# A change to a kernel

A Trainium2 kernel in Tile. Each change is traced through the code before it is run; then its result is given, and at the end why.

## The inputs

From the reference program:

~~~python
kernel_name = 'mk_perceiver_d2_seqx_r2_e4c3b0'
~~~

The reference program's inputs, by name, type and shape:

~~~text
x: float32 [1, 512, 512]
ctx_1024: float32 [1, 8192, 512]
mask_BxS2_bk0: bool [1, 8192]
mask_Bx1xSxS2_ik1: int32 [1, 1, 512, 8192]
L0_xattn_Wq: float32 [512, 512]
L0_xattn_bq: float32 [512]
L0_xattn_Wkv: float32 [1024, 512]
L0_xattn_bkv: float32 [1024]
L0_xattn_qn_w: float32 [32]
L0_xattn_qn_b: float32 [32]
L0_xattn_kn_w: float32 [32]
L0_xattn_kn_b: float32 [32]
L0_xattn_Wo: float32 [512, 512]
L0_xattn_bo: float32 [512]
L0_attn_w_qkv: float32 [512, 1536]
L0_attn_b_qkv: float32 [1536]
L0_attn_w_out: float32 [512, 512]
L0_attn_b_out: float32 [512]
L0_ffn_router: float32 [512, 8]
L0_ffn_W1: float32 [8, 512, 2048]
L0_ffn_W2: float32 [8, 2048, 512]
L1_xattn_Wq: float32 [512, 512]
L1_xattn_bq: float32 [512]
L1_xattn_Wk: float32 [512, 512]
L1_xattn_bk: float32 [512]
L1_xattn_Wv: float32 [512, 512]
L1_xattn_bv: float32 [512]
L1_xattn_Wo: float32 [512, 512]
L1_xattn_bo: float32 [512]
L1_attn_cantor_coords: float32 [1024]
L1_attn_Wq: float32 [512, 512]
L1_attn_Wk: float32 [512, 512]
L1_attn_Wv: float32 [512, 512]
L1_attn_Wo: float32 [512, 512]
L1_attn_bo: float32 [512]
L1_ffn_Wg: float32 [512, 8]
L1_ffn_W1: float32 [8, 512, 1024]
L1_ffn_W2: float32 [8, 1024, 512]
~~~

## The kernel

This version passes the check below. Parts that the changes do not touch are left out, as marked.

~~~python
import math
from contextlib import ExitStack
from types import SimpleNamespace
import concourse.bass as bass
import concourse.tile as tile
from concourse import mybir
from concourse._compat import with_exitstack
from concourse.masks import make_identity
F32 = mybir.dt.float32
BF16 = mybir.dt.bfloat16
F8 = mybir.dt.float8e4
I32 = mybir.dt.int32
# ... lines 13 to 16 left out
PSUM = bass.MemoryType.PSUM
P = 128
S = 512
D = 512
H = 16
HD = 32
# ... lines 23 to 25 left out
NG = 4
GH = 4
# ... lines 28 to 40 left out
SLOTS = 15
# ... lines 42 to 56 left out
):
# ... lines 58 to 87 left out
    with tile_pool(name="begins", bufs=1) as tmp, tile_pool(name="beginsps", bufs=1, space=PSUM) as tps:
# ... lines 89 to 113 left out
    earlier = const.tile([P, E, E], F32, name="earlier")
# ... lines 115 to 150 left out
    def load(pool, src, shape, tag, bufs=1):
# ... lines 152 to 154 left out
    def power(v):
        nc.scalar.activation(v, v, AF.Ln)
        nc.scalar.activation(v, v, AF.Exp, scale=-0.5)
        return v
    def inverse(to, src):
        nc.scalar.activation(to, src, AF.Ln)
        nc.scalar.activation(to, to, AF.Exp, scale=-1.0)
# ... lines 162 to 165 left out
    def layernorm_t(pool, psum, tag, xnT, off, order=range(NT), after=None):
        xn = pool.tile([P, NT, D], F32, name="xn", tag="xn", bufs=1)
        behind = None
        for i, t in enumerate(order):
            st = stats.pop(t, None)
# ... lines 171 to 188 left out
            if after is not None:
                if behind is not None:
                    after(behind, xn)
                behind = t
        if after is not None:
            after(behind, xn)
# ... lines 195 to 248 left out
    def q_transposed(pool, psum, qn, p):
# ... lines 250 to 256 left out
        qT = pool.tile([P, S], F32, name="qT", tag="qT", bufs=2)
        nc.scalar.copy(qT, tp)
        return qT
    def subtract_max(psum, m, qn, p):
        tp = psum.tile([P, 2, S], F32, name="mtp", tag="sc")
# ... lines 262 to 298 left out
    def attend_group(pool, psum, pacc, qn, kts, keys, values, mask, o_nat):
        def scores(qT, p, kt, w):
            ps = psum.tile([P, 2, S], F32, name="sc", tag="sc")
            m = mask(kt)
            for j in range(2):
                k = keys(kt, p, j)
                r = HR * j
                nc.tensor.matmul(
                    ps[:, j, 0:w], lhsT=k, rhs=qT[r : r + k.shape[0], 0:w],
# ... lines 308 to 313 left out
        def maxima(p, hooks):
            qT = q_transposed(pool, psum, qn, p)
            m = pool.tile([P, 2, S], F32, name="mx", tag="mx", bufs=2)
            for i, (kt, w) in enumerate(kts):
                ps = scores(qT, p, kt, w)
# ... lines 319 to 325 left out
        def weighted(qT, p, hooks):
            acc = pacc.tile([P, S], F32, name="acc", tag="acc")
            def values_of(i, pT):
                kt, w = kts[i]
                for j in range(2):
                    nc.tensor.matmul(
                        acc[HR * j : HR * j + HD + 1, 0:w], lhsT=values(kt, 2 * p + j),
                        rhs=pT[:, j, 0:w], start=(i == 0), stop=(i == len(kts) - 1),
                    )
            last = None
            for i, (kt, w) in enumerate(kts):
                ps = scores(qT, p, kt, w)
                pT = pool.tile([P, 2, S], F32, name="pT", tag="pT", bufs=2)
                nc.scalar.activation(pT[:, :, 0:w], ps[:, :, 0:w], AF.Exp)
                if last is not None:
                    values_of(i - 1, last)
                last = pT
# ... lines 343 to 350 left out
        at = min(4, len(kts) - 1)
        m0 = maxima(0, {})
        m1 = maxima(1, {at: lambda: shifted(m0, 0)})
        weighted(qT2[0], 0, {at: lambda: shifted(m1, 1)})
        weighted(qT2[1], 1, {})
    def key_projection(psum, tag, wk, src, off, n, bias, dst):
        ps = psum.tile([P, 2, n], F32, name="kps", tag=tag)
# ... lines 358 to 366 left out
        ps = psum.tile([P, n, P], F32, name="vps", tag=tag)
# ... lines 368 to 384 left out
    def cross_attention0():
        with ExitStack() as st:
# ... lines 387 to 389 left out
            pacc = st.enter_context(tile_pool(name="c0acc", bufs=1, space=PSUM))
# ... lines 391 to 414 left out
            for g in range(NG):
# ... lines 416 to 420 left out
                for i in range(NCHUNK // 2):
                    ps = psum.tile([P, n, 2 * P], F32, name="kvps", tag="sc")
# ... lines 423 to 470 left out
    def cross_attention1():
        with ExitStack() as st:
# ... lines 473 to 475 left out
            pacc = st.enter_context(tile_pool(name="c1acc", bufs=1, space=PSUM))
# ... lines 477 to 488 left out
            mp = st.enter_context(tile_pool(name="c1m", bufs=2))
            masked = mp.tile([P, NKT, S], F8, name="masked", tag="masked", bufs=1)
            for g in range(NG):
# ... lines 492 to 495 left out
                for i in range(NCHUNK):
                    if g == 0:
                        for k in range(i * TPC, (i + 1) * TPC):
                            mi = mp.tile([P, S], I32, name="mi", tag="mi")
                            nc.gpsimd.dma_start(out=mi, in_=a["mask"][:, k])
                            nc.vector.tensor_scalar(
                                masked[:, k, :], mi, 1.0, None, ALU.is_equal, saturate=False
# ... lines 503 to 516 left out
                attend_group(
# ... lines 518 to 520 left out
                    lambda k: (slice(0, S), masked[:, k, :]), o_nat,
                )
                finish_group(pool, psum, o_nat, wo)
    def tile_list(tmp, psum, counts, bad, tag, out):
# ... lines 525 to 533 left out
        ps = psum.tile([n, 1], F32, name="plc", tag=tag)
        nc.tensor.matmul(ps, lhsT=tri, rhs=some, start=True, stop=True)
# ... lines 536 to 538 left out
        taken = tmp.tile([n, SLOTS], F32, name="taken", tag="taken")
        nc.vector.tensor_scalar(taken, steps[0:n, 0:SLOTS], place, some, ALU.is_equal, ALU.mult)
        yield
        ps = psum.tile([1, SLOTS + 1], F32, name="row", tag=tag)
        nc.tensor.matmul(ps[:, 0:SLOTS], lhsT=begins, rhs=taken, start=True, stop=True)
        nc.tensor.matmul(ps[:, SLOTS : SLOTS + 1], lhsT=ones[0:n, 0:1], rhs=some, start=True, stop=True)
        across = psum.tile([SLOTS, P], F32, name="krp", tag=tag)
        nc.tensor.matmul(across, lhsT=taken, rhs=rows, start=True, stop=True)
# ... lines 547 to 550 left out
        row = tmp.tile([1, SLOTS + 1], F32, name="row", tag="row")
        nc.vector.tensor_copy(row, ps)
        engine = nc.vector if bad is None else nc.gpsimd
# ... lines 554 to 562 left out
    class Banks:
        def __init__(self, st, name):
            self.st, self.name, self.held = st, name, None
            self.again()
        def again(self, bufs=4):
            if self.held is not None:
                self.held.close()
            self.held = self.st.enter_context(ExitStack())
            self.pool = self.held.enter_context(tile_pool(name=self.name, bufs=bufs, space=PSUM))
            return self.pool
    def key_mask(pool, krow):
        t = pool.tile([P, SLOTS * P], BF16, name="kmask", tag="kmask", bufs=1)
# ... lines 575 to 582 left out
    def ctx_slots(pool, irow, bufs=4):
        slots = []
        step = CH // P
        _, index = nc.values_load_multi_w_load_instructions(
# ... lines 587 to 598 left out
    def in_quads(pool, psum, pacc, qT, wo, bv, late, splits=None):
        splits = splits or nc.vector
        count = [0]
        k = SimpleNamespace(ones32=ones[:, 0:HD], most={}, shifts={}, sums={}, o={}, d={}, bufs={"s": 3, "m": 3}, pairs=0, rowwise=False, negs={})
        k.pool, k.tags = psum, "sm"
        def tile_s(shape=(P, S), name="sc", dtype=F32):
            count[0] += 1
            tag = k.tags[count[0] % len(k.tags)]
            return k.pool.tile(list(shape), dtype, name=name, tag=tag, bufs=k.bufs[tag])
        def tile_pair(name):
            if not k.pairs:
                both = [tile_s(name=name) for _ in range(2)]
                return both, None
            t = k.pool.tile([P, 2, S], F32, name=name, tag="w", bufs=k.pairs)
            return [t[:, i, :] for i in range(2)], t
        def subtract(g, h, ps, w=S, start=False, stop=True):
            r = slice(HD * h, HD * h + 3)
            nc.tensor.matmul(ps, lhsT=ones16[r, :], rhs=k.shifts[g][r, 0:w], start=start, stop=stop)
        def shift_of(g):
            neg = k.negs.pop(g, None) or pool.tile([P, GH, NT], F32, name="neg", tag="neg")
# ... lines 619 to 621 left out
            def part(i):
                for h in (2 * i, 2 * i + 1):
                    tp = tile_s(name="mtp")
# ... lines 625 to 634 left out
                    to = mparts[g % 2][:, :, :, i].rearrange("p t h -> p h t")
                    splits.tensor_copy(to, rest)
                    if i < 2:
                        left = pool.tile([P, GH, NT], F32, name=f"left{i}", tag=f"left{i}")
                        splits.tensor_tensor(left, rest, to, ALU.subtract)
                        rest = left
            def rows():
                tb = tile_s((P, S), "stp", BF16)
                for t in range(NT):
                    nc.tensor.transpose(
                        tb[:, t * P : (t + 1) * P], mparts[g % 2][:, t].rearrange("p h r -> p (h r)"), ident16
                    )
                k.shifts[g] = pool.tile([P, S], BF16, name="shift", tag="shift", bufs=NG)
                nc.vector.tensor_copy(k.shifts[g], tb)
            if k.rowwise:
                return [split if k.rowwise == "whole" else top, rows]
            return [lambda: part(0), lambda: (part(1), split()), rows]
        def begin(g):
            k.sums[g] = [pacc.tile([P, S], F32, name=name, tag=name) for name in ("acc", "den")]
        def divided(g, r, d, acc, den):
            inverse(d[:, r], den)
            nc.vector.tensor_tensor(k.o[g][:, r], acc, d[:, r], ALU.mult)
            if bv is not None:
                nc.scalar.activation(k.o[g][:, r], k.o[g][:, r], AF.Identity, bias=bv[:, g : g + 1])
        def finish_part(g, r, acc, den):
            if g not in k.o:
                k.o[g] = late().tile([P, S], F32, name="o", tag="o", bufs=2)
            divided(g, r, late().tile([P, S], F32, name="d", tag="d", bufs=1), acc, den)
        def finish(g, pieces=1):
            if pieces > 1:
                for i in range(pieces):
                    r = slice(i * S // pieces, (i + 1) * S // pieces)
                    finish_part(g, r, k.sums[g][0][:, r], k.sums[g][1][:, r])
                return
            k.o[g] = late().tile([P, S], F32, name="o", tag="o", bufs=2)
            nc.scalar.copy(k.o[g], k.sums[g][0])
            k.d[g] = late().tile([P, S], F32, name="d", tag="d", bufs=1)
            nc.scalar.activation(k.d[g], k.sums[g][1], AF.Ln)
        def quotient(g):
            nc.scalar.activation(k.d[g], k.d[g], AF.Exp, scale=-1.0)
            nc.gpsimd.tensor_tensor(k.o[g], k.o[g], k.d[g], ALU.mult)
            if bv is not None:
                nc.scalar.activation(k.o[g], k.o[g], AF.Identity, bias=bv[:, g : g + 1])
        def outputs(g, tiles):
            both = [(t, ps) for i in range(0, len(tiles), 2) for t, ps in zip(tiles[i : i + 2], tile_pair("ops")[0])]
            if g == NG - 1:
                for t, ps in both:
                    nc.tensor.matmul(ps, lhsT=ident, rhs=x[:, t, :], start=True, stop=False)
            for t, ps in both:
                nc.tensor.matmul(
                    ps, lhsT=k.o[g][:, t * P : (t + 1) * P], rhs=wo()[:, g, :], start=(g < NG - 1), stop=True
                )
                if g == NG - 1:
                    x_from(t, ps)
                else:
                    nc.vector.tensor_tensor(x[:, t, :], x[:, t, :], ps, ALU.add)
        k.tile_s, k.tile_pair, k.subtract, k.shift_of = tile_s, tile_pair, subtract, shift_of
        k.begin, k.finish, k.finish_part, k.outputs, k.quotient = begin, finish, finish_part, outputs, quotient
        return k
    def in_order(order, steps, k):
        shifts = {}
        for step in order.split():
            name, *n = step[0], *[int(v) for v in step[1:].split(".") if v]
            if name == "S":
                g, i = n
                if i == 0:
                    shifts[g] = k.shift_of(g)
                shifts[g][i]()
            elif name == "D":
                k.quotient(*n)
            elif name == "O":
                k.outputs(n[0], range(2 * n[1], 2 * n[1] + 2))
            else:
                steps[name](*n)
    def attend_slots(pool, banks, pacc, kT, vN, qT, krow, wo, bv, late, keys, settle, values, unit, more, early, aside, beside, extra, plan, tail, phase=None):
        k = in_quads(pool, banks.pool, pacc, qT, wo, bv, late, nc.gpsimd)
        k.bufs["s"] = 4
        k.rowwise = True
        tops = k.tops = [pool.tile([P, GH, NT, 6], F32, name=f"tops{i}", tag=f"tops{i}", bufs=1) for i in range(2)]
        for t in tops:
            nc.gpsimd.memset(t, -BIG)
        tile_s, subtract, shift_of = k.tile_s, k.subtract, k.shift_of
        n = SLOTS
        def score(g, i, h, ps, stop):
            nc.tensor.matmul(
                ps, lhsT=kT[HD * h : HD * (h + 1), g, i * P : (i + 1) * P], rhs=qT[HD * h : HD * (h + 1), g, :],
                start=True, stop=stop,
            )
        whole = n * P // S
        rest = n * P - whole * S
        part = S - rest
        units = [[(t, c * S, S, c)] for c in range(whole) for t in range(NT)]
        units += [
            [(t, whole * S, rest, whole), (NT - 1, whole * S + t * part, part, whole + t)] for t in range(NT - 1)
        ]
        assert len(units) == n and (NT - 1) * part == rest
        def compare(g, i, h, ps):
            at = 0
            for t, lo, w, _ in units[i]:
                nc.tensor.matmul(
                    ps[:, at : at + w], lhsT=qT[HD * h : HD * (h + 1), g, t * P : (t + 1) * P],
                    rhs=kT[HD * h : HD * (h + 1), g, lo : lo + w], start=True, stop=True,
                )
                at += w
        def take(g, i, h, ps):
            at = 0
            for t, lo, w, to in units[i]:
                masked = pool.tile([P, S], F32, name="masked", tag="masked", bufs=2)
                nc.vector.tensor_tensor_reduce(
                    masked[:, 0:w], ps[:, at : at + w], krow[:, lo : lo + w], 1.0, -BIG, ALU.add, ALU.max,
                    accum_out=tops[g % 2][:, h, t, to : to + 1],
                )
                at += w
        def maxima(g, i):
            tiles = [tile_s() for _ in range(GH)]
            for h in range(GH):
                compare(g, i, h, tiles[h])
            for h in range(GH):
                take(g, i, h, tiles[h])
        made = [min(2, max(0, early - 2 * c)) for c in range(PAIRS)]
        todo = list(range(early, n))
        def keep(make, s):
            make(s)
            made[s // 2] += 1
            if made[s // 2] == 4:
                more()
        coming = [iter(range(n)), iter(range(n))]
        def compares(which):
            for c in which:
                if c in "01":
                    maxima(int(c), next(coming[int(c)]))
        value = lambda: keep(values, todo.pop(0))
        if phase is not None:
            phase(lambda s: keep(keys, s), value, compares)
        for s, which in enumerate(plan.split() if phase is None else ()):
            keep(keys, s)
            compares(which)
            if s == 3:
                aside()
            beside()
        for step in tail.split():
            for c in step:
                if c in "01":
                    compares(c)
                elif c == "s":
                    settle(n - 1)
                elif c == "a":
                    steps = shift_of(0)
                    steps[0]()
                elif c == "b":
                    steps[1]()
                else:
                    value()
            beside()
        assert not todo and next(coming[0], None) is None
        lead = next(coming[1])
        kmask = key_mask(pool, krow)
        def divide_banks(pairs):
            k.pairs, k.tags = pairs, "m"
            k.bufs["m"] = 7 - 2 * pairs
            k.pool = banks.again(k.bufs["m"])
        def without(g, i, h, ps):
            r = slice(HD * h, HD * h + 4)
            nc.tensor.matmul(
                ps, lhsT=kmask[r, i * P : (i + 1) * P], rhs=k.shifts[g][r, :], start=False, stop=True
            )
        divide_banks(2)
        fillers = list(enumerate(extra, 2))
        parts, dens = {g: [] for g in range(NG)}, {}
        behind = []
        def accumulate(lag, halves=(0, 1)):
            if len(behind) < lag:
                return
            g, i, pT = behind[0]
            r = slice(halves[0] * S // 2, (halves[-1] + 1) * S // 2)
            if i == 0 and halves[0] == 0:
                k.sums[g] = pacc.tile([P, S], F32, name="acc", tag="acc")
            for h in range(GH):
                nc.tensor.matmul(
                    k.sums[g][HD * h : HD * (h + 1), r],
                    lhsT=vN[:, i, g * P + HD * h : g * P + HD * (h + 1)],
                    rhs=pT[:, h, r], start=(i == 0 and halves[0] == 0), stop=(i == n - 1 and halves[-1] == 1),
                )
            if halves[-1] == 0:
                return
            behind.pop(0)
            if i == n - 1 and g < NG - 1:
                k.o[g] = late().tile([P, S], F32, name="o", tag="o", bufs=2)
                nc.scalar.copy(k.o[g], k.sums[g])
        def add_up(g, i, pT):
            engine = nc.gpsimd if g < NG - 1 else nc.vector
            if i % 4 == 0 or g == NG - 1 and i >= (n - 1) // 4 * 4:
                parts[g].append(pT)
                return
            to = parts[g][-1]
            if i % 4 == 1:
                to = late().tile([P, GH, S], F32, name="four", tag="four", bufs=5)
            engine.tensor_tensor(to, parts[g][-1], pT, ALU.add)
            parts[g][-1] = to
        def denominators(g, which, end):
            for j in which:
                if j == 0:
                    dens[g] = k.tile_s(name="den")
                for h in range(GH):
                    nc.tensor.matmul(
                        dens[g][HD * h : HD * (h + 1), :], lhsT=k.ones32, rhs=parts[g][j][:, h, :],
                        start=(j == 0), stop=(j == end - 1),
                    )
            if g < NG - 1:
                d = late().tile([P, S], F32, name="d", tag="d", bufs=1)
                nc.scalar.activation(d, dens[g], AF.Ln)
                dens[g] = d
        def divide(g):
            nc.scalar.activation(dens[g], dens[g], AF.Exp, scale=-1.0)
            nc.gpsimd.tensor_tensor(k.o[g], k.o[g], dens[g], ALU.mult)
            nc.gpsimd.tensor_scalar(k.o[g], k.o[g], bv[:, g : g + 1], None, ALU.add)
        def exp(pT, j, both):
            nc.scalar.activation(pT[:, 2 * j : 2 * j + 2, :], both, AF.Exp)
        for at in range(NG * n):
            g, i = divmod(at, n)
# ... lines 855 to 873 stand in the diff
            else:
                if k.pairs == 2:
                    divide_banks(3)
                w = [k.tile_pair("sc") for _ in range(2)]
                for h in range(GH):
                    score(g, i, h, w[h // 2][0][h % 2], False)
                for h in range(GH):
                    without(g, i, h, w[h // 2][0][h % 2])
                for j in range(2):
                    exp(pT, j, w[j][1])
                accumulate(2)
            add_up(g, i, pT)
            if i == n - 1 and g < NG - 1:
                fillers.extend((
                    (at + 3, lambda g=g: denominators(g, range(len(parts[g])), len(parts[g]))),
                    (at + 4, lambda g=g: divide(g)),
                    (at + (13 if g == NG - 2 else 10), lambda g=g: k.outputs(g, (0, 1))),
                    (at + (14 if g == NG - 2 else 11), lambda g=g: k.outputs(g, (2, 3))),
                ))
            behind.append((g, i, pT))
            fillers.sort(key=lambda f: f[0])
            if fillers and fillers[0][0] <= at:
                fillers.pop(0)[1]()
            if g == NG - 1 and i >= n - 2:
                lone = n - (n - 1) // 4 * 4
                whole = (n - 1) // 4
                end = whole + lone
                denominators(g, range(0, whole - 1) if i == n - 2 else range(whole - 1, end - 2), end)
        accumulate(1)
        denominators(NG - 1, range(end - 2, end), end)
        accumulate(1)
        for _, f in fillers:
            f()
        for i in range(2):
            r = slice(i * S // 2, (i + 1) * S // 2)
            k.finish_part(NG - 1, r, k.sums[NG - 1][:, r], dens[NG - 1][:, r])
        k.outputs(NG - 1, range(NT))
    def columns(pool, vector, tag):
        t = pool.tile([P, NG], F32, name=tag, tag=tag, bufs=1)
        nc.gpsimd.dma_start(out=t, in_=vector.rearrange("(g p) -> p g", p=P))
        return t
    biases = {}
    def columns_of(name):
        bq = columns(const, a[f"{name}_bq"], f"{name}_bq")
        nc.gpsimd.tensor_scalar(bq, bq, SCALE, None, ALU.mult)
        bk = padded_columns(const, a[f"{name}_bkT"], f"{name}_bk")
        biases[name] = bq, bk, columns(const, a[f"{name}_bv"], f"{name}_bv")
    def centre(pool, w):
        w = w.rearrange("p c (h d) -> p c h d", d=HD)
        shape = [P, w.shape[1], w.shape[2]]
        m = pool.tile(shape, F32, name="wm", tag=f"wm{shape[1]}_{shape[2]}")
        nc.vector.tensor_reduce(m, w, AX.X, ALU.add)
        nc.vector.tensor_scalar(m, m, 1.0 / HD, None, ALU.mult)
        nc.vector.tensor_tensor(w, w, m.unsqueeze(3).to_broadcast(shape + [HD]), ALU.subtract)
    def cross_slots0():
        with ExitStack() as st:
            pool = st.enter_context(tile_pool(name="f0", bufs=2))
            pacc = st.enter_context(tile_pool(name="f0acc", bufs=1, space=PSUM))
            banks = Banks(st, "f0ps")
            psum = banks.pool
            qT = pool.tile([P, NG, S], F32, name="qTf", tag="qTf", bufs=1)
            kT = pool.tile([P, NG, SLOTS * P], F32, name="kTf", tag="kTf", bufs=1)
            vN = pool.tile([P, SLOTS, D], F32, name="vNf", tag="vNf", bufs=1)
            kv = ExitStack()
            kvp = kv.enter_context(tile_pool(name="f0k", bufs=2))
            qp = kv.enter_context(tile_pool(name="f0q", bufs=2))
            wq = load(qp, a["L0_xattn_WqT"], [P, NC, D], "wq")
            wkv = kvp.tile([P, NG, NC, 2 * P], F32, name="wkvf", tag="wkvf", bufs=1)
            for g in range(NG):
                nc.scalar.dma_start(out=wkv[:, g], in_=a["L0_xattn_WkvT"][:, g])
            bq = bcast(qp, "L0_xattn_bq", D)
            bk = kvp.tile([P, D], F32, name="bkf", tag="bkf", bufs=1)
            nc.sync.dma_start(out=bk, in_=a["L0_xattn_bkv"][0:D].partition_broadcast(P))
            rows = qp.tile([4, GH, HD], F32, name="nrows", tag="nrows", bufs=1)
            for i, name in enumerate(("qn_w", "qn_b", "kn_w", "kn_b")):
                nc.gpsimd.dma_start(
                    out=rows[i : i + 1], in_=a[f"L0_xattn_{name}"].partition_broadcast(GH).unsqueeze(0)
                )
            bv = columns(pool, a["L0_xattn_bkv"][D : 2 * D], "bvC")
            bo = qp.tile([P, D], F32, name="boF", tag="boF", bufs=1)
            counts = qp.tile([P, NKT], F32, name="cnt0", tag="cnt", bufs=1)
            nc.vector.tensor_copy(counts, c8)
            found = []
            for _ in tile_list(qp, psum, counts, None, "s", found):
                pass
            irow, listed, krow_d = found
            slots, more = ctx_slots(kvp, irow, 5)
            for _ in range(4):
                more()
# ... lines 963 to 996 left out
            def turned(t):
# ... lines 998 to 1000 left out
                nc.scalar.activation(
                    qT[:, :, t * P : (t + 1) * P], tp, AF.Identity, scale=qs[:, 0:1], bias=qs[:, 1:2]
# ... lines 1003 to 1024 left out
            def settle(s):
# ... lines 1026 to 1028 left out
                nc.scalar.activation(
                    kT[:, :, s * P : (s + 1) * P], tp, AF.Identity, scale=nw[:, 2:3], bias=nw[:, 3:4]
# ... lines 1031 to 1039 left out
            def scanned():
                for _ in range(32 * (scan.at + 1) // SCANS - 32 * scan.at // SCANS):
                    scan.step(kvp)
                scan.at += 1
# ... lines 1044 to 1075 left out
            def listing():
                if not scan.steps:
                    scan.steps = scan.finish(late(), banks.pool, "m")
                next(scan.steps, None)
            def late():
                if not over:
                    kv.close()
                    over["pool"] = st.enter_context(tile_pool(name="f0w", bufs=2))
                    over["wo"] = load(over["pool"], a["L0_xattn_WoT"], [P, NG, D], "wof")
                return over["pool"]
            attend_slots(
                pool, banks, pacc, kT, vN, qT, krow, lambda: over["wo"], bv, late, keys, settle, values, unit,
# ... lines 1088 to 1097 left out
    def cross_slots1(irow, krow_d, vN):
        with ExitStack() as st:
            pool = st.enter_context(tile_pool(name="f1", bufs=2))
            pacc = st.enter_context(tile_pool(name="f1acc", bufs=1, space=PSUM))
            banks = Banks(st, "f1ps")
            psum = banks.pool
            qT = pool.tile([P, NG, S], F32, name="qTf", tag="qTf", bufs=1)
            kT = pool.tile([P, NG, SLOTS * P], F32, name="kTf", tag="kTf", bufs=1)
# ... lines 1106 to 1121 left out
            for g in range(NG):
# ... lines 1123 to 1128 left out
                nc.scalar.activation(qT[:, g, :], ps, AF.Identity, scale=SCALE, bias=bq[:, g : g + 1])
            def keys(s):
# ... lines 1131 to 1141 left out
                for j, g in enumerate(groups):
                    nc.scalar.activation(
                        kT[:, g, first : first + m * P], ps[:, j].rearrange("p m k -> p (m k)"), AF.Identity,
# ... lines 1145 to 1156 left out
            def late():
                if not over:
                    kv.close()
                    over["pool"] = st.enter_context(tile_pool(name="f1w", bufs=2))
                    over["wo"] = load(over["pool"], a["L1_xattn_WoT"], [P, NG, D], "wof")
                return over["pool"]
            attend_slots(
                pool, banks, pacc, kT, vN, qT, krow, lambda: over["wo"], bv, late, keys, lambda s: None, values, lambda s: None,
                more, AHEAD, lambda: add_bias(bo), lambda: None, [], PLAN1, LATE1,
            )
    class MaskScan:
        def __init__(self, pieces):
# ... lines 1169 to 1171 left out
            self.i = self.at = 0
            self.steps = None
        def step(self, pool):
# ... lines 1175 to 1177 left out
            mi = pool.tile([P, n, S], I32, name="mi8", tag="mi8", bufs=3)
            tc.keep_in_program_order(nc.sync.dma_start(out=mi, in_=a["mask"][:, i * n : (i + 1) * n]))
            to = slice(i * n, (i + 1) * n)
            tc.keep_in_program_order(nc.gpsimd.tensor_scalar(self.first[:, to], mi[:, :, 0], -1.0, None, ALU.mult))
            for j in range(n):
                c = slice(i * n + j, i * n + j + 1)
                square = pool.tile([P, S], F32, name="square", tag="square", bufs=1)
                tc.keep_in_program_order(
                    nc.scalar.activation(
                        square, mi[:, j, :], AF.Square, bias=self.first[:, c], accum_out=self.spread[:, c]
# ... lines 1188 to 1205 left out
    class ValuesAhead:
# ... lines 1207 to 1210 left out
        def load(self):
            self.wv = load(self.pool, a["L1_xattn_WvT"], [P, NG, NC, P], "wva")
            self.slots, self.more = ctx_slots(self.pool, self.irow, 2)
            for _ in range(2):
                self.more()
        def part(self, ps):
            s, j = self.parts.pop(0)
# ... lines 1218 to 1228 left out
        def room(self, i):
            if i < 4:
                self.late = self.pool.tile([P, NT, D], F32, name="gota", tag="wva", bufs=1) if i == 0 else self.late
                return self.late[:, i, :]
            if i % 2 == 0:
                self.late = self.pool.tile([P, 2, D], F32, name="gotb", tag="cslot", bufs=2)
            return self.late[:, i % 2, :]
# ... lines 1236 to 1253 left out
    def project(k, w, xnT, off, to, bias, scale):
        ps = k.tile_s(name="prj")
# ... lines 1256 to 1261 left out
    def self_attention0(pool, ahead=None):
        with ExitStack() as st:
            psum = st.enter_context(tile_pool(name="s0ps", bufs=3, space=PSUM))
            pacc = st.enter_context(tile_pool(name="s0acc", bufs=1, space=PSUM))
            before = pool.tile([P, P], BF16, name="before", tag="before", bufs=1)
# ... lines 1267 to 1280 left out
            qT = pool.tile([P, NG, S], F32, name="qTs", tag="qTs", bufs=1)
            kT = pool.tile([P, NG, S], F32, name="kTs", tag="kTs", bufs=1)
            vN = pool.tile([P, NT, D], F32, name="vNs", tag="vNs", bufs=1)
            k = in_quads(pool, psum, pacc, qT, lambda: wo, bv, lambda: pool)
            k.rowwise = "whole"
            last = []
            def query(g):
                project(k, lambda c: wq[:, c, g * P : (g + 1) * P], xnT, 0, qT[:, g, :], bq[:, g : g + 1], SCALE)
            def key(g):
                project(k, lambda c: wk[:, g, c], xnT, 0, kT[:, g, :], bk[:, g : g + 1], 1.0)
            def value(t):
                ps = k.tile_s(name="vps")
# ... lines 1293 to 1300 left out
            def scores(g, i):
                t = NT - 1 - i
                w = (t + 1) * P
                tiles = [k.tile_s() for _ in range(GH)]
                for h in range(GH):
                    r = slice(HD * h, HD * (h + 1))
                    nc.tensor.matmul(
                        tiles[h][:, 0:w], lhsT=kT[r, g, t * P : (t + 1) * P], rhs=qT[r, g, 0:w],
# ... lines 1309 to 1313 left out
            def maxima(g, t):
                w = S - t * P
                tiles = [k.tile_s() for _ in range(GH)]
                for h in range(GH):
                    r = slice(HD * h, HD * (h + 1))
                    nc.tensor.matmul(
                        tiles[h][:, 0:w], lhsT=qT[r, g, t * P : (t + 1) * P], rhs=kT[r, g, t * P : S],
# ... lines 1321 to 1328 left out
            def sums():
                if not last:
                    return
                g, i, w, pT = last.pop()
# ... lines 1333 to 1335 left out
                for what in range(2):
                    for h in range(GH):
                        nc.tensor.matmul(
                            k.sums[g][what][HD * h : HD * (h + 1), 0:w],
                            lhsT=k.ones32 if what else vN[:, t, g * P + HD * h : g * P + HD * (h + 1)],
                            rhs=pT[:, h, 0:w], start=(i == 0), stop=(i == NT - 1),
                        )
            def weighted(g, i):
                tiles, w = scores(g, i)
                pT = pool.tile([P, GH, S], F32, name="pT", tag="pT", bufs=4)
                for h in range(GH):
                    nc.scalar.activation(pT[:, h, 0:w], tiles[h][:, 0:w], AF.Exp)
                nc.gpsimd.affine_select(
                    out=pT[:, :, w - P : w], in_=pT[:, :, w - P : w], compare_op=ALU.is_ge, fill=0.0,
                    base=0, pattern=[[0, GH], [-1, P]], channel_multiplier=1,
                )
                sums()
                if g < NG - 1:
                    last.append((g, i, w, pT))
                else:
                    pTs[NT - 1 - i] = pT
            def finish(g):
                sums()
                k.finish(g)
            pTs = {}
            def part():
                if ahead is not None:
                    ahead.part(k.tile_s(name="pva"))
            def end(t):
                r = slice(t * P, (t + 1) * P)
                both = [k.tile_s(name=name) for name in ("accq", "denq")]
                for what in range(2):
                    for i in range(t, NT):
                        for h in range(GH):
                            nc.tensor.matmul(
                                both[what][HD * h : HD * (h + 1), 0:P],
                                lhsT=k.ones32 if what else vN[:, i, (NG - 1) * P + HD * h : (NG - 1) * P + HD * (h + 1)],
                                rhs=pTs[i][:, h, r], start=(i == t), stop=(i == NT - 1),
                            )
                k.finish_part(NG - 1, r, *[b[:, 0:P] for b in both])
# ... lines 1376 to 1385 left out
    def self_attention1(pool):
        W = S + 2 * PAD
        with ExitStack() as st:
            psum = st.enter_context(tile_pool(name="s1ps", bufs=3, space=PSUM))
            pacc = st.enter_context(tile_pool(name="s1acc", bufs=1, space=PSUM))
# ... lines 1391 to 1397 left out
            kT = pool.tile([P, NG, W], F32, name="kTw", tag="kTs", bufs=1)
            for t in (xnT, kT):
                nc.gpsimd.memset(t[:, :, 0:PAD], 0.0)
                nc.gpsimd.memset(t[:, :, PAD + S : W], 0.0)
            qT = pool.tile([P, NG, S], F32, name="qTs", tag="qTs", bufs=1)
            vw = pool.tile([P, NW + 1, D], F32, name="vw", tag="vw", bufs=1)
            k = in_quads(pool, psum, pacc, qT, lambda: wo, None, lambda: pool)
            pTs = {}
            def query(g):
                project(k, lambda c: wq[:, c, g * P : (g + 1) * P], xnT, PAD, qT[:, g, :], None, SCALE)
            def key(g):
                project(k, lambda c: wk[:, g, c], xnT, PAD, kT[:, g, PAD : PAD + S], None, 1.0)
            def value(i):
                w = 2 * i
                n = min(P, W - w * BAND)
                ps = k.tile_s(name="vps")
# ... lines 1414 to 1426 left out
            def maxima(g):
                tiles = [k.tile_s() for _ in range(GH)]
                for w in range(NW):
                    for h in range(GH):
                        r = slice(HD * h, HD * (h + 1))
                        nc.tensor.matmul(
                            tiles[h][:, w * BAND : (w + 1) * BAND],
                            lhsT=kT[r, g, w * BAND : w * BAND + P], rhs=qT[r, g, w * BAND : (w + 1) * BAND],
# ... lines 1435 to 1439 left out
            def weighted(g):
                s = k.most[g]
                pTs[g] = pool.tile([P, GH, S], F32, name="pTw", tag="pT", bufs=2)
                tiles = [k.tile_s(name="shf") for _ in range(GH)]
                for h in range(GH):
                    k.subtract(g, h, tiles[h], start=True)
                for h in range(GH):
                    nc.vector.tensor_tensor(s[:, h, :], s[:, h, :], tiles[h], ALU.add)
                    nc.scalar.activation(pTs[g][:, h, :], s[:, h, :], AF.Exp)
            def finish(g):
                k.begin(g)
                acc, den = k.sums[g]
                for w in range(NW):
                    for h in range(GH):
                        nc.tensor.matmul(
                            acc[HD * h : HD * (h + 1), w * BAND : (w + 1) * BAND],
                            lhsT=vw[:, w, g * P + HD * h : g * P + HD * (h + 1)],
                            rhs=pTs[g][:, h, w * BAND : (w + 1) * BAND], start=(w == 0), stop=(w == NW - 1),
                        )
                for h in range(GH):
                    nc.tensor.matmul(
                        den[HD * h : HD * (h + 1), :], lhsT=k.ones32, rhs=pTs[g][:, h, :], start=True, stop=True
# ... lines 1462 to 1469 left out
    def gates_of(pool, ps, softmax_first):
# ... lines 1471 to 1481 left out
        nc.scalar.activation(ex, ex, AF.Exp)
# ... lines 1483 to 1490 left out
        one, other = by.unsqueeze(3).to_broadcast(four), by.unsqueeze(2).to_broadcast(four)
        c1 = pool.tile(four, F32, name="c1", tag="c1", bufs=1)
        c2 = pool.tile(four, F32, name="c2", tag="c2", bufs=1)
        nc.vector.tensor_tensor(c1, other, one, ALU.is_equal)
        nc.vector.tensor_tensor(c1, c1, earlier.unsqueeze(1).to_broadcast(four), ALU.mult)
        nc.vector.tensor_tensor(c2, other, one, ALU.is_gt)
# ... lines 1497 to 1507 left out
        ps = psum.tile([P, P], F32, name="fill", tag="h", bufs=4)
# ... lines 1509 to 1516 left out
        ps = psum.tile([P, NT + 1, E], F32, name="pos", tag="m")
# ... lines 1518 to 1542 left out
        row = pool.tile([P, 2 * E + 1], F32, name="erow", tag="erow", bufs=1)
        for to, of in ((0, number), (E + 1, count)):
            nc.vector.tensor_tensor(cmp, has, of.unsqueeze(1).to_broadcast(sq), ALU.mult)
            nc.vector.tensor_reduce(row[:, to : to + E], cmp, AX.X, ALU.add)
        more = pool.tile([P, E], F32, name="more", tag="more", bufs=1)
# ... lines 1548 to 1564 left out
    def packed_places(keep, pool, psum, place, gate, caps, room, by_dma):
# ... lines 1566 to 1570 left out
        ok, row = t8("ok"), t8("prow")
# ... lines 1572 to 1599 left out
        ps = psum.tile([P, nblk], F32, name="lists", tag="m")
        for k in range(2 * NT):
            at = pool.tile([P, P], F32, name="at1", tag="at1", bufs=2)
            nc.vector.tensor_scalar(at, steps[:, 0:P], inside[:, k : k + 1], None, ALU.is_equal)
            nc.tensor.matmul(ps, lhsT=at, rhs=past[:, k, :], start=(k == 0), stop=(k == 2 * NT - 1))
# ... lines 1605 to 1624 left out
    def ffn(wp, pool, full, w1, w2, ff, layer, act, softmax_first, caps, order, ahead=None):
# ... lines 1626 to 1629 left out
        W = 256
# ... lines 1631 to 1643 left out
        with ExitStack() as st:
            psum = st.enter_context(tile_pool(name="fps", bufs=2, space=PSUM))
            pacc = st.enter_context(tile_pool(name="facc", bufs=1, space=PSUM))
            inner = st.enter_context(tile_pool(name="finner", bufs=2))
            xnT = inner.tile([P, NC, S], F32, name="xnTf", tag="xnTf", bufs=1)
            logits = psum.tile([P, NT, E], F32, name="lps", tag="h", bufs=4)
            def busy(n):
                if ahead is None:
                    fill(psum, n)
                for _ in range(n // 4 if ahead is not None else 0):
# ... lines 1654 to 1670 left out
            _, experts = nc.values_load_multi_w_load_instructions(
# ... lines 1672 to 1702 left out
            def gather():
                k = caps[0]
                at = inner.tile([P, NT, W], F32, name="at", tag="hT", bufs=2)
                one_hot(at[:, :, 0:k], 0, False)
                for i in range(2):
                    ps = psum.tile([P, 2, W], F32, name="gps", tag="m")
                    for j in range(2):
                        c = 2 * i + j
                        for t in range(NT):
                            nc.tensor.matmul(
                                ps[:, j, 0:k], lhsT=xn[:, t, c * P : (c + 1) * P], rhs=at[:, t, 0:k],
# ... lines 1714 to 1775 left out
            def hidden(i):
                if pair and i >= n * by_dma:
                    return hidden_rows(i)
                r, c = divmod(i, n)
                k = caps[r]
                w1, _ = get(i)
# ... lines 1782 to 1793 left out
            def back(i, hT):
                if i >= n * by_dma:
                    return back_rows(i, hT)
                r, c = divmod(i, n)
                k = caps[r]
                _, w2 = get(i)
# ... lines 1800 to 1824 left out
            def store(done):
                if not stored or stored[0][1] > done:
                    return False
                lo, end = stored.pop(0)
# ... lines 1829 to 1831 left out
            def fetch_answers(j):
                for t in range(NT):
                    if ahead is None:
                        got = inner.tile([P, D], F32, name="got", tag="got", bufs=8)
                    else:
                        got = ahead.room(len(late))
# ... lines 1838 to 1841 left out
                    late.append((got, gates[:, j, t : t + 1], t))
            def add_answers():
                while late:
                    got, g, t = late.pop(0)
# ... lines 1846 to 1854 left out
            late, gates, of = [], None, None
            def fetch():
                if blocks:
                    b = blocks.pop(0)
                    waiting.append((b, transposed(b)))
            for _ in range(3):
                fetch()
            def next_tokens(r):
                if r < E:
                    end = total if r == by_dma else starts[r] + caps[r]
                    while waiting and waiting[0][0] * P < end:
                        waiting.pop(0)[1]()
# ... lines 1867 to 1912 left out
        if not full:
# ... lines 1914 to 1925 left out
    def rest(wp, pool, weights, irow, place, gate, xn, n, act, caps):
        with ExitStack() as st:
            psum = st.enter_context(tile_pool(name="rps", bufs=2, space=PSUM))
            pacc = st.enter_context(tile_pool(name="racc", bufs=1, space=PSUM))
            big = st.enter_context(tile_pool(name="rest", bufs=1))
            for r in range(E):
# ... lines 1932 to 1936 left out
                with tc.If(count > caps[r]):
                    _, (expert,) = nc.values_load_multi_w_load_instructions(
# ... lines 1939 to 1943 left out
                    at = big.tile([P, NT, S], F32, name="at2", tag="at2")
                    for t in range(NT):
                        nc.vector.tensor_scalar(at[:, t, 0:k], steps[:, 0:k], off[:, t : t + 1], None, ALU.is_equal)
                    xg = big.tile([P, NC, S], F32, name="xg2", tag="xg2")
                    for c in range(NC):
                        ps = psum.tile([P, S], F32, name="gps2", tag="m")
                        for t in range(NT):
                            nc.tensor.matmul(
                                ps[:, 0:k], lhsT=xn[:, t, c * P : (c + 1) * P], rhs=at[:, t, 0:k],
# ... lines 1953 to 1955 left out
                    for t in range(NT):
                        nc.vector.tensor_scalar(at[:, t, 0:k], at[:, t, 0:k], gate[:, t, r : r + 1], None, ALU.mult)
# ... lines 1958 to 1978 left out
                    for b in range(0, k, P):
                        m = min(P, k - b)
                        rows = []
                        for src, name in ((yT, "yb2"), (at, "gb2")):
# ... lines 1983 to 2009 left out
    def self_and_ffn(name, attend, full, *of_ffn, **ahead):
        with ExitStack() as st:
# ... lines 2012 to 2014 left out
            with tile_pool(name=f"{name}f", bufs=2) as pool:
                ffn(wp, pool, full, *of_ffn, **ahead)
    scans = {}
    def rest_of_layer0(full=False, **ahead):
        self_and_ffn(
            "l0", self_attention0, full, a["L0_ffn_W1"], a["L0_ffn_W2"], 2048, 0, silu, False,
            CAPS0, tuple(reversed(range(NT))), **ahead,
        )
    def rest_of_layer1(full=False):
        self_and_ffn(
            "l1", self_attention1, full, a["L1_ffn_W1"], a["L1_ffn_W2"], 1024, 1,
# ... lines 2026 to 2036 left out
    irow1, _, krow1 = scans[0].list
# ... lines 2038 to 2047 left out
    n = nc.values_load(
        worst, min_val=0, max_val=2 * NKT,
        skip_runtime_bounds_check_because="a count of at most NKT, or that and NKT",
# ... lines 2051 to 2084 left out
def _band():
# ... lines 2086 to 2088 left out
    for i in range(S):
        np.add.at(count[i], np.clip(i + off, 0, S - 1), 1.0)
    band = np.full((P, S), -BIG)
# ... lines 2092 to 2151 left out
~~~

## The check

Each version is built for the chip and then run in the instruction-level simulator with its race detector on. The run must end, and the outputs must be finite and agree with the reference within bounds. A version can fail by a data race, a semaphore race, a deadlock, NaN or inf, wrong values, a read of memory that it has not written, or a refusal by the build. The simulator fills memory that was never written with NaN and refuses most reads of bytes that still belong to an earlier tile. Tile gives a tile its slot at its first write; tiles of one tag take their slots in the order in which the code first writes them, while other ready work may be reordered; a deadlock over slots is found when the kernel is built.

## Change 1, to the kernel above

~~~diff
--- before.py
+++ after.py
@@ -855,19 +855,29 @@
             mg, mi = divmod(at + n + lead, n)
             pT = late().tile([P, GH, S], F32, name="pT", tag="pT", bufs=5)
             if mg < NG:
-                for j in range(2):
-                    w, both = k.tile_pair("sc")
+                early = k.tile_pair("sc")
+                def two_scores(j, w):
+                    for h in range(2):
+                        score(g, i, 2 * j + h, w[0][h], False)
+                def two_weights(j, w):
+                    for h in range(2):
+                        without(g, i, 2 * j + h, w[0][h])
+                    exp(pT, j, w[1])
+                def two_maxima(j):
                     m = [k.tile_s(name="scm") for _ in range(2)]
                     for h in range(2):
-                        score(g, i, 2 * j + h, w[h], False)
+                        compare(mg, mi, 2 * j + h, m[h])
                     for h in range(2):
-                        compare(mg, mi, 2 * (1 - j) + h, m[h])
-                    for h in range(2):
-                        without(g, i, 2 * j + h, w[h])
-                    exp(pT, j, both)
-                    for h in range(2):
-                        take(mg, mi, 2 * (1 - j) + h, m[h])
-                    accumulate(1, (j,))
+                        take(mg, mi, 2 * j + h, m[h])
+                two_scores(0, early)
+                two_maxima(1)
+                accumulate(1, (0,))
+                two_weights(0, early)
+                other = k.tile_pair("sc")
+                two_scores(1, other)
+                two_maxima(0)
+                two_weights(1, other)
+                accumulate(1, (1,))
                 if mi == n - 1:
                     for j, f in zip((1, 3), shift_of(mg)):
                         fillers.append((at + j, f))
~~~

### Trace

**Step 1. The diff, line by line.**
- `early = k.tile_pair("sc")` rebinds the parameter `early` and takes one "w" pair: [P, 2, S] F32, two PSUM banks.
- `two_scores(j, w)` calls `score` into `w[0][h]`, heads 2j and 2j+1.
- `two_weights(j, w)` calls `without` into the same banks, then `exp(pT, j, w[1])` on ScalarE.
- `two_maxima(j)` takes two "m" tiles, calls `compare` into them and `take` out of them, heads 2j and 2j+1.
- New order: scores 0, maxima 1, accumulate half 0, weights 0, `other` pair, scores 1, maxima 0, weights 1, accumulate half 1.
- The `mi == n - 1` block keeps its place.

**Step 2. Names.** Does rebinding `early` spoil a later use? The parameter is read in `made = [min(2, max(0, early - 2 * c)) ...]` and `todo = list(range(early, n))`. Both are evaluated before the loop, and `keep`, `value` and `more` do not read it. `attend_slots` is printed whole apart from the lines the diff supplies, and no other use appears. The new functions read `g`, `i`, `mg`, `mi` and `pT` when called, which is within the same trip. `tile_pair` returns `[t[:, i, :] for i in range(2)], t`, so `w[0][h]` is one bank and `w[1]` the whole tile. The early branch that returns `None` needs `k.pairs` to be 0. `divide_banks(2)` ran before the loop, and `divide_banks(3)` comes only in the else branch, after the last trip with `mg < NG`. The names are sound.

**Step 3. Head coverage.** Heads scored are 0,1 and then 2,3. `exp` writes `pT[:, 0:2]`, then `pT[:, 2:4]`. Heads compared are 2,3 and then 0,1, as the removed `2 * (1 - j) + h` gave. At at=0, `lead` is the next trip of group 1, so mg=1 and mi=lead. In a middle trip the formula simply moves on, and at mi=14 all four heads have been taken before `shift_of(mg)` is called. Every column of `tops[mg % 2]` gets the write it got before.

**Step 4. PSUM space and slots.** "w" holds 2 pairs, 4 banks. `k.bufs["m"] = 7 - 2 * 2` gives 3. "acc" is one. The sum is 8, the full PSUM, and unchanged.

Can slots deadlock? Trip t writes `early` in slot A and `other` in slot B, and trip t+1 reuses A and then B. The write to A at t+1 waits for exp(0) of trip t. That exp waits for `without` of trip t, which is earlier on the tensor queue. B likewise waits for exp(1) of trip t. The two pairs `outputs` takes in a filler are filled and read inside that call, before later pairs.

For "m", in the first trip `two_maxima(1)` takes slots 0 and 1 and `two_maxima(0)` takes 2 and 0. The second use of slot 0 waits for VectorE's first `take`, which needs its compare and `krow`, both earlier. `den` and `stp` tiles are also read soon after being filled. No first write waits on a reader that comes after it in the code.

**Step 5. Accumulating before the exp.** Does `accumulate(1, (0,))`, now ahead of `two_weights(0, early)`, read an unwritten `pT`? At at=0 `behind` is empty and `len(behind) < lag` returns, for both halves. At at=1 `behind[0]` is (0, 0, pT of trip 0), whose four heads were written by both exps of trip 0. The matmul reads `pT[:, h, 0:256]` for all h, and the current `pT` is appended only after the branch. In a middle trip the same holds: the previous trip's exp(1) is earlier on ScalarE and depends on nothing later. Half 0 returns at `if halves[-1] == 0`, and half 1 pops. Each trip pairs the halves in order.

**Step 6. The acc bank across groups.** At at=15, `behind[0]` is (0, 14). Half 1 ends it with `stop`, then `nc.scalar.copy(k.o[g], k.sums[g])`, after weights 1. At at=16, `behind[0]` is (1, 0), and half 0 takes a new "acc" slot with start=True. It waits for the copy, issued one trip earlier. That copy waits only on work that stands earlier in the code, the matmuls of trip 15 included. No cycle forms.

**Step 7. Written-bits.** The Trainium skill's PSUM page says a `first_mm` matmul clears the bits of the whole 2 KiB bank on the quadrants it writes. Between `score` (start=True) and `without` (start=False) of one bank now come two compares, their possible second pieces, and four accumulate matmuls. Do any start into that bank? Compares write "m" banks and accumulate writes "acc", and live tiles occupy other banks. So `without` still adds to the score.

In acc, half 0 of i=0 starts per quadrant, clearing all 512 columns. Half 1 without start finds clear bits and overwrites columns 256:512. The intervening `without`, scores and compares touch other banks. For i=1 to 14 the bits are set and both halves add.

**Step 8. Bank conflicts.** The skill's PSUM page warns that different row tiles of TensorE may not write one bank at once. `score` and `without` for one head both begin at partition HD*(2j+h), so they share a row tile in their bank. The two heads of a pair have separate banks. Each accumulate matmul contracts all 128 partitions and writes its own quadrant. Reuse of a "w" or "m" bank by another head waits for ScalarE's or VectorE's read, which follows the former writes. ScalarE reads `early` while TensorE writes `other` or "m", in other banks. Nothing unordered remains.

**Step 9. Operands and the rest.** No operand, shape, dtype or engine is new. `kmask` and `shifts[g]` were written before the loop or by earlier trips, and the fillers producing `shifts[mg]` keep their times at+1 and at+3. `add_up` still reads `pT` after both exps. The 5 `pT` slots see the previous tile's first half read sooner, while the second half is still read at the trip's end, as before. At the switch to 3 pairs, every pair and "m" tile of the old pool has been read in code order.

**Step 10. Forecast.** No fault was found. The riskiest new access is the first-half accumulate ahead of the current exp. It is closed by `g, i, pT = behind[0]`, with the append only after the branch. The other risk, a group left open between `score` and `without`, closes because the intervening matmuls write other banks. The left-out helper lines do not bear on the order inside this branch. The version is expected to pass.

Verdict before the run: it passes the check (chance of passing: 93 in 100).

### Result

The version passed the check.

## Why change 1 passed

A near version failed with a data race:

~~~text
PsumBankConflict: PSUM bank conflict (core 0): PE WRITE(sc_1555) and the earlier PE WRITE(sc_1555) both use PSUM bank 1, partitions 0-31, and nothing orders them: the earlier instruction is PE instruction #332 and engine PE is only synchronized with PE instructions through #319. PSUM collision: two Tensor Engine matmuls from different row tiles (stationary operands at SBUF partitions 0 and 32, tiling mode 32x128) write the same PSUM bank quadrant (partitions 0-127 and 0-127) without ordering. The PE array runs different row tiles of one tiling mode concurrently; on trn2 this is NRT error 1004 (PSUM_COLLISION) at 4 or more fp32 columns per matmul and silently wrong sums at 1-2 columns.
[cut]
~~~

From that version to this one (the hunks that bear on the fault; one other is left out):

~~~diff
--- before.py
+++ after.py
@@ -716,8 +716,8 @@
         tile_s, subtract, shift_of = k.tile_s, k.subtract, k.shift_of
         n = SLOTS
-        def score(g, i, h, ps, q=slice(0, S)):
+        def score(g, i, h, ps, stop):
             nc.tensor.matmul(
-                ps, lhsT=kT[HD * h : HD * (h + 1), g, i * P : (i + 1) * P], rhs=qT[HD * h : HD * (h + 1), g, q],
-                start=True, stop=False,
+                ps, lhsT=kT[HD * h : HD * (h + 1), g, i * P : (i + 1) * P], rhs=qT[HD * h : HD * (h + 1), g, :],
+                start=True, stop=stop,
             )
         whole = n * P // S
@@ -845,61 +849,43 @@
             nc.gpsimd.tensor_tensor(k.o[g], k.o[g], dens[g], ALU.mult)
             nc.gpsimd.tensor_scalar(k.o[g], k.o[g], bv[:, g : g + 1], None, ALU.add)
-        def exp(pT, j, both, q=slice(0, S)):
-            nc.scalar.activation(pT[:, 2 * j : 2 * j + 2, q], both, AF.Exp)
-        full = NG * n - n - lead
-        pTs = {}
-        def half_scores(at, j, q):
-            if j == 0 and q == 0:
-                pTs[at] = late().tile([P, GH, S], F32, name="pT", tag="pT", bufs=5)
-            g, i = divmod(at, n)
-            cols = slice(q * S // 2, (q + 1) * S // 2)
-            w = k.pool.tile([P, 2, S // 2], F32, name="sc", tag="h", bufs=3)
-            for h in range(2):
-                score(g, i, 2 * j + h, w[:, h, :], cols)
-            def close():
-                for h in range(2):
-                    without(g, i, 2 * j + h, w[:, h, :], cols)
-                exp(pTs[at], j, w, cols)
-            return close
-        def two_maxima(at, j):
-            mg, mi = divmod(at + n + lead, n)
-            m = [k.tile_s(name="scm") for _ in range(2)]
-            for h in range(2):
-                compare(mg, mi, 2 * j + h, m[h])
-            return lambda: [take(mg, mi, 2 * j + h, m[h]) for h in range(2)]
-        def rows_phase(at):
-            if at >= 0:
-                a = half_scores(at, 1, 0)
-                taken = two_maxima(at, 0)
-                a()
-                taken()
-                b = half_scores(at, 1, 1)
-            if at + 1 < full:
-                c = half_scores(at + 1, 0, 0)
-            if at >= 0:
-                b()
-            if at + 1 < full:
-                taken = two_maxima(at + 1, 1)
-                c()
-                taken()
-                half_scores(at + 1, 0, 1)()
-        rows_phase(-1)
+        def exp(pT, j, both):
+            nc.scalar.activation(pT[:, 2 * j : 2 * j + 2, :], both, AF.Exp)
         for at in range(NG * n):
             g, i = divmod(at, n)
             mg, mi = divmod(at + n + lead, n)
-            if at < full:
-                rows_phase(at)
-                pT = pTs.pop(at)
-                accumulate(1)
+            pT = late().tile([P, GH, S], F32, name="pT", tag="pT", bufs=5)
+            if mg < NG:
+                early = k.tile_pair("sc")
+                def two_scores(j, w):
+                    for h in range(2):
+                        score(g, i, 2 * j + h, w[0][h], False)
+                def two_weights(j, w):
+                    for h in range(2):
+                        without(g, i, 2 * j + h, w[0][h])
+                    exp(pT, j, w[1])
+                def two_maxima(j):
+                    m = [k.tile_s(name="scm") for _ in range(2)]
+                    for h in range(2):
+                        compare(mg, mi, 2 * j + h, m[h])
+                    for h in range(2):
+                        take(mg, mi, 2 * j + h, m[h])
+                two_scores(0, early)
+                two_maxima(1)
+                accumulate(1, (0,))
+                two_weights(0, early)
+                other = k.tile_pair("sc")
+                two_scores(1, other)
+                two_maxima(0)
+                two_weights(1, other)
+                accumulate(1, (1,))
                 if mi == n - 1:
                     for j, f in zip((1, 3), shift_of(mg)):
                         fillers.append((at + j, f))
             else:
-                if at == full:
-                    divide_banks(3, 1)
-                pT = late().tile([P, GH, S], F32, name="pT", tag="pT", bufs=5)
+                if k.pairs == 2:
+                    divide_banks(3)
                 w = [k.tile_pair("sc") for _ in range(2)]
                 for h in range(GH):
-                    score(g, i, h, w[h // 2][0][h % 2])
+                    score(g, i, h, w[h // 2][0][h % 2], False)
                 for h in range(GH):
                     without(g, i, h, w[h // 2][0][h % 2])
~~~

The change leaves the score groups of the first pair open longer. In each trip with `mg < NG`, `two_scores(0, early)` starts heads 0 and 1, and `without` closes them only after the compares and `accumulate(1, (0,))`.

The easiest break is two heads' matmuls meeting in one PSUM bank, because head h has its stationary operand at partition 32h, a row tile of its own. `t = k.pool.tile([P, 2, S], F32, name=name, tag="w", bufs=k.pairs)` prevents it: with S = 512 in F32, each `t[:, i, :]` is 2048 bytes, exactly one bank. In a bank, `score` and `without` use one head's row tile.

The near version used `w = k.pool.tile([P, 2, S // 2], F32, name="sc", tag="h", bufs=3)`: 2 × 256 × 4 = 2048 bytes, so both heads shared one bank. Its message names `sc_1555`, bank 1, and stationary operands at partitions 0 and 32, which fits heads 0 and 1 of one such tile. PE instruction #332 was unordered, with PE synchronized only through #319. Which two matmuls these were is not printed; likely two among the `score` and `without` calls.

The deciding rule is in the message and in the Trainium skill's PSUM page: different row tiles may not write one bank at the same time.

The early accumulate is safe because `behind[0]` is an earlier trip's `pT`.

On a chip. No chip run of this version is shown, and a pass in the simulator leaves that open.

The trace in hindsight. The forecast was right. Step 8 decided it: "The two heads of a pair have separate banks", which recounts to 512 × 4 = 2048 bytes per head.

Step 4 has a false detail: "The two pairs `outputs` takes in a filler". Each of the fillers that call `outputs` calls `k.outputs(g, (0, 1))` or `k.outputs(g, (2, 3))`, and two tiles make one trip of `range(0, len(tiles), 2)`, so a call takes one pair. That shifts which "w" slot comes next: of the next trip's two pairs, one waits for an earlier exp and the other for VectorE's adds out of the filler's pair, and both stand earlier in the code.

The bank total, 4 + 3 + 1 = 8, and the trips at 0, 1, 15 and 16 recount as written. Step 9 rests partly on left-out lines for `kmask` and the shifts. The pass settles the doubts about slot deadlock, in the build, and the written-bits, in the simulator.

To carry over. When matmuls of heads at different start partitions are reordered or their tiles reshaped, compute the bytes each head's output takes and check that no bank quadrant receives two row tiles of one tiling mode without an order between them. For an accumulate moved ahead of an exp, check which trip's tile it reads.
